# A change to a kernel

A Trainium2 kernel in Tile. Each change is traced through the code before it is run; then its result is given, and at the end why.

## The inputs

From the reference program:

~~~python
kernel_name = 'mk_seq_preln_d1_jaxref_r4_b75da5'
~~~

The reference program's inputs, by name, type and shape:

~~~text
L0_attn_x: float32 [4, 2048, 256]
L0_attn_Wq: float32 [256, 256]
L0_attn_bq: float32 [256]
L0_attn_Wk: float32 [256, 256]
L0_attn_bk: float32 [256]
L0_attn_Wv: float32 [256, 256]
L0_attn_bv: float32 [256]
L0_attn_Wo: float32 [256, 256]
L0_attn_bo: float32 [256]
L0_attn_prior_lambda: float32 []
L0_ffn_wqkv: float32 [2, 256, 1536]
L0_ffn_q_scale: float32 [2, 64]
L0_ffn_k_scale: float32 [2, 64]
L0_ffn_wo: float32 [2, 512, 256]
L0_ffn_ln_g: float32 [2, 256]
L0_ffn_ln_b: float32 [2, 256]
L0_ffn_w1: float32 [2, 256, 1364]
L0_ffn_b1: float32 [2, 1364]
L0_ffn_w2: float32 [2, 682, 256]
L0_ffn_b2: float32 [2, 256]
~~~

## The kernel

This version passes the check below. Parts that the changes do not touch are left out, as marked.

~~~python
from contextlib import ExitStack
from functools import partial
import numpy as np
import concourse.bass as bass
import concourse.tile as tile
from concourse import mybir
from concourse._compat import with_exitstack
F32 = mybir.dt.float32
F32R = mybir.dt.float32r
BF16 = mybir.dt.bfloat16
AF = mybir.ActivationFunctionType
ALU = mybir.AluOpType
AX = mybir.AxisListType
PSUM = bass.MemoryType.PSUM
DRAM = bass.MemoryType.DRAM
P = 128
SHIFT = (0, 112), (112, P - 1)
D = 256
B, N = 4, 2048
NC = N // P
QT = 512
NQT = N // QT
NH, HD = 16, 16
VS = HD + 1
VW = NH * VS + 16
K1 = 3 * HD
HALF = P // 2
# ... lines 28 to 42 stand in the diff
INNER = LH * LD
HID = 682
FULL = HID // P
TAIL = HID - FULL * P
TB = 64
NB = 2 * FULL + 1
EPS = 1e-5
SLOTS, FETCH_AT = 32, -70
AT = {
    "spread": (-20, -11, -8),
    "product": (-1, 5, 22),
# ... lines 54 to 89 left out
    for at in (0, 2 * P):
# ... lines 91 to 102 left out
    half = np.arange(0, LD, 2, dtype=np.float32)
# ... lines 104 to 112 left out
class Timetable:
    def __init__(self):
        self.runs = {}
        self.slot = 0
    def put(self, slot, piece):
        self.runs.setdefault(slot, []).append(piece)
    def add(self, gen, start, stride=1):
        def piece():
            steps = next(gen, self)
            if steps is not self:
                self.put(self.slot + (steps or stride), piece)
        self.put(start, piece)
    def run(self, until=None):
        while self.runs and (until is None or self.slot < until):
            for piece in self.runs.pop(self.slot, []):
# ... lines 128 to 152 left out
):
    nc = tc.nc
    batches = x.shape[0]
    cp = ctx.enter_context(tc.tile_pool(name="const", bufs=1))
    small = ctx.enter_context(tc.tile_pool(name="small", bufs=4))
    dp = ctx.enter_context(tc.tile_pool(name="dram", bufs=1, space=DRAM))
# ... lines 159 to 164 left out
    lw, b1s, b2s, tables = [], [], [], []
    for l in range(DEPTH):
        w = {key: [P, 2, 2 * INNER] for key in "qkv"}
        w["wo"] = [P, 2, 4 * D]
        w["w1"] = [P, 2, 2 * NB * P]
        w["w2"] = [P, 2, (FULL + 1) * D]
        lw.append({key: dp.tile(v, F32, tag=f"{key}{l}", name=f"{key}{l}") for key, v in w.items()})
# ... lines 172 to 178 stand in the diff
            for _ in range(3):
                yield
        def staged(width, name):
            return wp.tile([P, width], F32, tag="s", name=f"s_{name}")
        def store(s, dst, at, name):
            width = s.shape[1]
            h = wp.tile([P, width], F32R, tag="h", name=f"h_{name}", bufs=1)
            low = wp.tile([P, width], F32R, tag="l", name=f"l_{name}", bufs=1)
            nc.gpsimd.tensor_copy(h, s)
            nc.gpsimd.tensor_tensor(low, s, h.bitcast(F32), ALU.subtract)
            yield from landing()
            load(dst[:, 0, at : at + width], h.bitcast(F32))
            load(dst[:, 1, at : at + width], low.bitcast(F32))
        for l in range(DEPTH):
# ... lines 193 to 196 left out
            lb = wp.tile([P, 2, 2], F32, tag="lb", name=f"lb{l}")
            sc = wp.tile([P, 2, LD], F32, tag="sc", name=f"sc{l}")
# ... lines 199 to 214 left out
            for i, key in enumerate("qkv"):
                for k in range(2):
# ... lines 217 to 221 left out
                    yield from landing()
                    yield from store(s, w[key], k * INNER, name)
                    yield
            for i in range(2):
# ... lines 226 to 230 left out
                yield from landing()
                yield from store(s, w["wo"], 2 * i * D, f"wo{l}{i}")
                yield
            half = LD // 2
            for c in range(0, NC, 2):
# ... lines 236 to 239 left out
                yield from landing()
# ... lines 241 to 251 left out
                yield from landing()
                load(tables[l][:, c : c + 2], tb)
                yield
            for k in range(2):
                rows = l_w1[l, k * P : (k + 1) * P, :]
                for at, n in ((0, 3), (3, 2), (FULL, 3), (FULL + 3, 2), (2 * FULL, 1)):
                    name = f"w1{l}{k}{at}"
                    s = staged(n * P, name)
                    if n > 1:
                        i, first = divmod(at, FULL)
                        first = i * HID + first * P
                        load(s, rows[:, first : first + n * P])
# ... lines 264 to 267 left out
                    for _ in range(3):
                        yield from landing()
                    yield from on_pe()
                    ps = psum(f"b1_{name}")
                    for i in range(n):
                        nc.tensor.matmul(
                            ps[:, i : i + 1], s[:, i * P : (i + 1) * P], lb[:, 1, k : k + 1],
                            start=True, stop=True,
# ... lines 276 to 281 stand in the diff
                    yield
            for i in range(0, FULL + 1, 2):
                name = f"w2{l}{i}"
                s = staged(2 * D, name)
                n = min(2, FULL - i)
                load(
                    s[:, : n * D].rearrange("p (k f) -> p k f", f=D),
# ... lines 289 to 294 left out
                yield from landing()
                yield from store(s, w["w2"], i * D, name)
# ... lines 297 to 300 left out
    def norm_stats(parts, name, pinned=False):
        n = len(parts)
        mv = small.tile([P, n, 2], F32, tag=f"mv{n}", name=f"mv_{name}")
        for i, pieces in enumerate(parts):
            st = small.tile([P, len(pieces), 6], F32, tag=f"st{len(pieces)}", name=f"st_{name}_{i}")
            for j, piece in enumerate(pieces):
                stats = nc.vector.bn_stats(st[:, j, :], piece)
                if pinned:
                    tc.keep_in_program_order(stats)
            nc.vector.bn_aggr(mv[:, i, :], st)
        var = small.tile([P, n], F32, tag=f"var{n}", name=f"var_{name}")
        nc.vector.tensor_copy(var, mv[:, :, 1])
        rstd = small.tile([P, n], F32, tag=f"rstd{n}", name=f"rstd_{name}")
        inverse_root(rstd, var, EPS, ALU.add)
        return mv, rstd
# ... lines 316 to 330 stand in the diff
        return rows(t)[4 * g * P : (4 * g + 4) * P, :].rearrange("(c p) d -> p c d", p=P)
    def kept(key):
        return [
            dp.tile([NC, P, D], F32, tag=f"{key}{b}", name=f"{key}{b}") for b in range(batches)
        ]
    x1s, fs = kept("x1"), [kept(f"f{l}") for l in range(DEPTH)]
    def attention():
        with ExitStack() as es:
            lp = es.enter_context(tc.tile_pool(name="lw", bufs=2))
            qp = es.enter_context(tc.tile_pool(name="ap", bufs=2))
            vp = es.enter_context(tc.tile_pool(name="av", bufs=1))
            ep = es.enter_context(tc.tile_pool(name="ae", bufs=8))
            kp = es.enter_context(tc.tile_pool(name="ak", bufs=1))
# ... lines 344 to 354 stand in the diff
                t = xp.tile([P, 4, D], F32, tag="x", name=f"x{b}_{g}")
                queue.dma_start(t, chunks(x[b].rearrange("(c p) d -> c p d", p=P), g))
                return t
            x_first = hp.tile([P, NC, D], F32, tag="oall", name="x_first")
            def load_first(g):
                nc.sync.dma_start(
                    x_first[:, 4 * g : 4 * g + 4], group(x[0].rearrange("(c p) d -> c p d", p=P), g)
                )
            lead_in = es.enter_context(ExitStack())
            lead_in.enter_context(
# ... lines 365 to 378 left out
            def split_w(i):
                s = staged_w.pop(i)
# ... lines 381 to 394 left out
            scratch_v = {b: dp.tile([NC, P, VW], F32, tag=f"sv{b}", name=f"sv{b}") for b in range(1, batches)}
# ... lines 396 to 404 left out
            def other_operands():
                q1.extend(operand(f"q1{i}", QT) for i in range(2, Q_BUFS))
                q2.append(operand("q20", N // 2))
                k2.extend(operand(f"k2{i}", QT, 1.0) for i in range(Q_BUFS))
                k1.append(operand("k11", N // 2))
                kds.append(operand("kd1", QT))
                q2.append(operand("q21", N // 2))
            k2, q2 = [], []
            ins = {}
            def first_stats(g):
# ... lines 415 to 421 left out
                nc.vector.tensor_scalar(var, mv[:, :, 1], EPS, None, ALU.add)
# ... lines 423 to 426 left out
            def first_scaled(g, eng):
                scaled(eng, x_first[:, 4 * g : 4 * g + 4], *ins.pop(g))
            stacks = [
                [
                    [dp.tile([8, K1, N], F32, tag=f"sm{i}{m}{b}", name=f"sm{i}{m}_{b}") for m in range(2)]
                    for i in range(2)
                ]
                for b in range(batches)
            ]
            stacks_d = [
                [dp.tile([8, K1, N // 2], F32, tag=f"sd{m}{b}", name=f"sd{m}_{b}") for m in range(2)]
# ... lines 438 to 448 stand in the diff
            def normed(b, g, xt):
                mv = small.tile([P, 4, 2], F32, tag="mv4", name=f"mv_a{b}_{g}")
                for i in range(4):
                    st = small.tile([P, 1, 6], F32, tag="st1", name=f"st_a{b}_{g}_{i}")
                    nc.vector.bn_stats(st[:, 0, :], xt[:, i])
                    nc.vector.bn_aggr(mv[:, i, :], st)
# ... lines 455 to 457 left out
                nc.vector.tensor_scalar(var, mv[:, :, 1], EPS, None, ALU.add)
# ... lines 459 to 465 left out
                yield from turned(b, g, xt)
            def scaled(eng, xt, neg, rstd):
                for i in range(4):
                    eng.tensor_scalar(
                        xt[:, i], xt[:, i], neg[:, i : i + 1], rstd[:, i : i + 1], ALU.add, ALU.mult
                    )
            def turned(b, g, xt):
# ... lines 473 to 476 left out
                for k in range(2):
                    yield from on_pe()
                    ps = psum(f"xt_{b}_{g}_{k}")
                    for i in range(4):
                        nc.tensor.transpose(
                            ps[:, i * P : (i + 1) * P], xt[:, i, k * P : (k + 1) * P], ident
                        )
                    yield from behind()
# ... lines 485 to 490 stand in the diff
                        stack[:, at * HD : (at + 1) * HD, cols],
                        part[a],
                    )
            def f32r_parts(part, full, name):
                nc.gpsimd.tensor_copy(part[:, 0], full)
                nc.gpsimd.tensor_tensor(part[:, 1], full, part[:, 0].bitcast(F32), ALU.subtract)
            def project_qk(b, i, m, g, given=None):
                name = f"{b}_{i}_{m}_{g}"
                yield from on_pe()
# ... lines 500 to 510 stand in the diff
                    nc.scalar.activation(given[0], ps, AF.Identity, bias=bias)
                    nc.vector.scalar_tensor_tensor(
# ... lines 513 to 521 stand in the diff
                    return
                part = qp.tile([P, 2, QT], F32R, tag="part", name=f"part_{name}", bufs=PART)
                f32r_parts(part, full, name)
                fillers.put(
                    fillers.slot + 4,
                    partial(
                        store, nc.sync, stacks[b][i][m], slice(g * QT, (g + 1) * QT),
# ... lines 529 to 532 left out
            def differences(b, m, i):
                name = f"{b}_{m}_{i}"
                left, right = keys.pop((m, 2 * i)), keys.pop((m, 2 * i + 1))
                part = qp.tile([P, 2, QT], F32R, tag="part", name=f"partd_{name}", bufs=PART)
                nc.gpsimd.tensor_tensor(right, right, left, ALU.subtract)
                f32r_parts(part, right, name)
# ... lines 539 to 544 left out
            def first_tiles():
                def halves(t):
                    return [t[:, a] for a in range(2)]
                for n in range(2):
                    yield halves(qp.tile([P, 2, QT], F32R, tag="part", name=f"first_p{n}", bufs=PART))
# ... lines 550 to 554 left out
                yield [lp.tile([P, QT], F32R, tag="s", name=f"first_s{a}") for a in range(2)]
            def first_differences(i, given):
                left, right = keys.pop((0, 2 * i)), keys.pop((0, 2 * i + 1))
                nc.vector.tensor_tensor(right, right, left, ALU.subtract)
                nc.vector.tensor_copy(given[0], right)
                nc.vector.tensor_tensor(given[1], right, given[0].bitcast(F32), ALU.subtract)
            def hand_over(dst, halves, at, parts, of):
                for half in halves:
                    for n, a in enumerate(of):
                        first = half * HALF + n * HD
                        nc.sync.dma_start(
                            dst[first : first + HD, at : at + QT].bitcast(F32),
                            parts[a][:HD].bitcast(F32),
                        )
            def keep(queue, stack, g, parts, of):
                for at, a in enumerate(of):
                    queue.dma_start(
                        stack[:, at * HD : (at + 1) * HD, g * QT : (g + 1) * QT],
                        parts[a].bitcast(F32),
                    )
            def by_head(t):
                return t[:, : NH * VS].rearrange("p (h d) -> p h d", d=VS)
            def project_v(b, g, pair):
                c = 4 * g + 2 * pair
# ... lines 579 to 591 stand in the diff
                else:
                    ts = [
                        vp.tile([P, VW], F32, tag="v", name=f"v_{b}_{c + i}", bufs=V_BUFS) for i in range(2)
                    ]
                    vs[b, c], vs[b, c + 1] = ts
                for t in ts:
                    nc.gpsimd.memset(by_head(t)[:, :, HD:], 1.0)
                    nc.gpsimd.memset(t[:, NH * VS :], 0.0)
                yield from behind()
                for i in range(2):
                    dst = by_head(ts[i])[:, :, :HD]
                    src = ps[:, i * D : (i + 1) * D].rearrange("p (h d) -> p h d", d=HD)
                    bias = bv_sb.rearrange("p (h d) -> p h d", d=HD)
                    if b:
                        nc.vector.tensor_tensor(dst, src, bias, ALU.add)
# ... lines 607 to 612 stand in the diff
            def load_v(b, c):
                t = vs[b, c] = vp.tile([P, VW], F32, tag="v", name=f"v_{b}_{c}", bufs=V_BUFS)
                nc.sync.dma_start(t, scratch_v[b][c])
            def projections(b, parts):
                ahead = {}
                if "first" in parts:
                    ahead[0] = load_x(b, 0)
                    yield 12
                for g in range(4):
                    if "first" in parts:
                        xt = ahead.pop(g)
                        if g < 3:
                            ahead[g + 1] = load_x(b, g + 1)
                        yield from normed(b, g, xt)
                        for i in range(2):
                            yield from project_qk(b, i, 0, g)
                    if "second" in parts:
                        for i in range(2):
                            yield from project_qk(b, i, 1, g)
                    if "v" in parts:
                        for pair in range(2):
                            yield from project_v(b, g, pair)
                    if g % 2:
                        for m in range(2):
                            if ("first", "second")[m] in parts:
                                yield from differences(b, m, g // 2)
# ... lines 639 to 641 left out
            def load_halves(dst, src, starts, n):
                for half, at in enumerate(starts):
# ... lines 644 to 646 left out
            def load_piece(dst, piece, i, turn):
                h, at = divmod(piece, NQT)
                if h < batches * NH:
                    of, m, r = own_stack(stacks, h)
                    first = (at * QT + turn * P) % N
                    load_halves(dst[piece % Q_BUFS], of[i][m][r], (first, first), QT)
# ... lines 653 to 661 left out
            def in_band(first, at):
                off = at * P - (REACH - 1)
                lo, hi = max(first, off), min(first + QT, off + BAND)
                return lo - first, hi - first, lo - off, hi - off
            tops = {}
            def by_band(qc, kt):
                at = WIDE + kt * QT - qc * P
                first = WIDE - (REACH - 1)
                return wide[:, at : at + QT] if first - QT < at < first + BAND else None
            mores, pairs = {}, {}
            def chunk(u):
                return (u + TURN) % NC
            def apart(u, half):
                return any(by_band(chunk(u), 2 * half + i) is not None for i in range(2))
            def in_pair(u, right):
                return sorted(range(2), key=lambda half: apart(u, half) == bool(right))
            def pair_of_products(u, right):
                h = u // NC
                for ahead in (h, h + 1):
                    if ahead not in tops:
                        tops[ahead] = small.tile([P, NC, 4], F32, tag="tops", name=f"tops_{ahead}")
                        nc.gpsimd.memset(tops[ahead], LOWEST)
                for half in in_pair(u, right):
                    rows = half_rows(half)
                    if right and not apart(u, half):
# ... lines 687 to 693 stand in the diff
                    )
            def tile_max(u, right, half):
                ps = pairs.pop((u, right, half))
                qc, kt = chunk(u), 2 * half + right
                top = tops[u // NC][:, qc, kt : kt + 1]
                prior = by_band(qc, kt)
                if prior is None:
                    nc.vector.tensor_reduce(top, ps, AX.X, ALU.max)
                else:
# ... lines 703 to 717 stand in the diff
                    neg.rearrange("p a c -> p (a c)"), tops.pop(h), AX.X, ALU.max, negate=True
                )
                yield
                part = small.tile([P, 2, 2, NC // 2], F32R, tag="negp", name=f"negp_{h}")
                nc.vector.tensor_copy(part[:, :, 0], neg)
                yield
                nc.vector.tensor_tensor(part[:, :, 1], neg, part[:, :, 0].bitcast(F32), ALU.subtract)
# ... lines 725 to 752 left out
            def score_pair(s, n):
                h, kc = divmod(s, NC)
                for j in tiles_of(s)[n]:
                    rows = half_rows(j // 2)
                    ps = sums[s, j] = psum(f"s2_{s}_{j}")
# ... lines 758 to 761 left out
                    )
            def add_priors(s, n):
                for j in tiles_of(s)[n]:
                    if by_dve(s, j):
                        lo, hi, blo, bhi = prior_of(s, j)
                        ps = sums[s, j]
                        nc.vector.tensor_tensor(ps[:, lo:hi], ps[:, lo:hi], band[:, blo:bhi], ALU.add)
# ... lines 769 to 774 stand in the diff
                if kc == 0:
                    accs[h] = pacc.tile([P, QT], F32, tag="acc", name=f"acc_{h}")
                acc = accs[h]
                for j in range(NQT):
                    nc.tensor.matmul(
                        acc[32 * j : 32 * j + 32, :], vs[b, kc][:, own * VS : own * VS + 32],
                        es_.pop((s, j)), start=kc == 0, stop=kc == NC - 1,
                    )
            def kept_sums(h):
                o = outs[h] = op.tile([P, QT], F32, tag="o", name=f"o_{h}")
                acc, half = accs.pop(h), QT // 2
# ... lines 786 to 795 left out
            def normalize(h):
# ... lines 797 to 799 left out
                o = outs.pop(h).rearrange("p (c d) -> p c d", d=32)
# ... lines 801 to 806 left out
            def residual(b):
                last = b == batches - 1
                queue = nc.sync if last else nc.gpsimd
                x1s_ = {}
                def fetch(g):
                    t = x1s_[g] = load_x(b, g, queue, apart_by_four)
                    add = partial(
                        nc.gpsimd.tensor_tensor,
                        t, t, bo_sb.unsqueeze(1).to_broadcast([P, 4, D]), ALU.add,
                    )
                    if last:
                        tc.keep_in_program_order(add())
                    else:
                        fillers.put(fillers.slot + 6, add)
                if not last:
# ... lines 822 to 824 left out
                for n in range(8):
                    g, k = divmod(n, 2)
                    if k == 0:
                        oTs.append([
# ... lines 829 to 831 left out
                    yield from on_pe()
                    ps = psum(f"oT_{b}_{g}_{k}")
# ... lines 834 to 837 left out
                            ident,
                        )
                    yield from behind()
                    by_chunk = ps.rearrange("p (c j t) -> p c j t", c=4, j=4)
                    high, rest = (
                        oTs[g][a][:, k].rearrange("p (j c t) -> p c j t", c=4, j=4) for a in range(2)
                    )
# ... lines 845 to 850 stand in the diff
                for g in range(4):
                    x1 = x1s_.pop(g)
                    oT = oTs[g]
# ... lines 854 to 871 stand in the diff
                        yield 2
                        st = small.tile([P, 1, 6], F32, tag="st1", name=f"st_f{b}_{g}_{i}")
                        nc.vector.bn_stats(st[:, 0, :], x1[:, i])
                        nc.vector.bn_aggr(mv[:, i, :], st)
                    var = small.tile([P, 4], F32, tag="var4", name=f"var_f{b}_{g}")
                    rstd = small.tile([P, 4], F32, tag="rstd4", name=f"rstd_f{b}_{g}")
                    nc.vector.tensor_scalar(var, mv[:, :, 1], EPS, None, ALU.add)
# ... lines 879 to 882 left out
                    if not last:
                        yield
                    for i in range(4):
                        if last:
                            nc.scalar.activation(f[:, i], x1[:, i], AF.Identity, bias=neg[:, i : i + 1])
                            nc.scalar.activation(f[:, i], f[:, i], AF.Copy, scale=rstd[:, i : i + 1])
                        else:
                            nc.gpsimd.tensor_scalar(
                                f[:, i], x1[:, i], neg[:, i : i + 1], rstd[:, i : i + 1],
                                ALU.add, ALU.mult,
                            )
                    queue.dma_start(apart_by_four(fs[0][b], g), f)
                    if g < 2:
                        if last:
                            fetch(g + 2)
                        else:
                            fillers.put(fillers.slot + 5, partial(fetch, g + 2))
# ... lines 900 to 971 left out
            first = WIDE - (REACH - 1)
            nc.gpsimd.memset(wide[:, :first], 0.0)
            nc.gpsimd.memset(wide[:, first + BAND :], 0.0)
            nc.vector.tensor_copy(wide[:, first : first + BAND], band)
            units = NH * NC
            total = batches * units
            fillers, end, sums_end = Timetable(), iter(()), iter(())
            active = [0]
            def counted(gen):
                active[0] += 1
                yield from gen
                active[0] -= 1
            def when_quiet(gen):
                for steps in gen:
                    yield steps
                    while active[0]:
# ... lines 988 to 1003 stand in the diff
            transfers = es.enter_context(ExitStack())
            transfers.enter_context(tc.manual_schedule(engines={mybir.EngineType.Pool, mybir.EngineType.SP}))
            for t in range(total + LEAD + 4):
                if t == total:
                    transfers.close()
                h, at = divmod(t, NC)
                if at == (LOAD_AT if h else SECOND) and h + 1 < batches * NH:
                    load_keys(h + 1)
                if at == WEIGHTS_AT and 0 < h < batches * NH:
                    load_weights(h)
                if t % 4 == 1:
                    load_piece(q1, t // 4 + AHEAD, 0, TURN)
                if (t - LEAD) % 4 == 1 and t - LEAD > -4 * AHEAD:
                    load_piece(k2, (t - LEAD) // 4 + AHEAD, 1, 0)
                for step in ORDER if t >= LEAD else FIRST:
                    what, u = step.rstrip("'"), t - step.count("'")
# ... lines 1020 to 1039 stand in the diff
                                both_max(u, half)
                        if what == "m" and u % NC == NC - 1:
                            end = negated(u // NC)
                    elif what in "FE":
                        fill(t, int(what == "E"))
                    elif not 0 <= s < total:
                        continue
                    elif what in "AB":
                        score_pair(s, int(what == "B"))
                    elif what[0] == "b":
                        add_priors(s, int(what == "bB"))
                    elif what[0] == "x":
                        weights(s, in_turn(s)[int(what[1])])
                    else:
                        weigh(s)
                s = t - LEAD - 1
                b, at = divmod(s - (NH - 1) * NC, NH * NC)
                if 0 <= at < NC and 0 <= b < batches - 1:
                    load_v(b + 1, at)
            phase["at"] = None
            fillers.run()
    def local_layers():
        with ExitStack() as es:
            def pool(name, bufs, **kwargs):
                return es.enter_context(
                    tc.tile_pool(name=name, bufs=bufs, reuse_waits="tile", **kwargs)
                )
            w1p, tp, fp, wp, w2p = (
                pool("fw1", 1), pool("ft", 2), pool("f", 1), pool("fw", 2), pool("fw2", 1)
            )
            pp, pq = pool("fp", 6, space=PSUM), pool("fpq", 2, space=PSUM)
            def psum(name):
                banks = pq if name.startswith("qkv_") else pp
                return banks.tile([P, 512], F32, tag="ps", name=name)
# ... lines 1074 to 1077 left out
            def load(l, keys):
                for key in keys:
                    src = lw[l][key]
                    p = w1p if key in "qkv" else w2p
                    t = p.tile(list(src.shape), F32R, tag=f"w{key}", name=f"w{key}_{l}")
# ... lines 1083 to 1092 left out
            def each(f, n):
                return [partial(f, i) for i in range(n)]
            def fetch(l, b, g):
# ... lines 1096 to 1100 left out
                first = 4 * g * P - 1
                if g:
                    nc.sync.dma_start(
                        sh, flat[first : first + 4 * P, P:].rearrange("(c p) d -> p c d", p=P)
# ... lines 1105 to 1115 left out
            def project(at, l, b, c):
# ... lines 1117 to 1119 left out
                def start():
# ... lines 1121 to 1124 left out
                    ps = m["hps"] = psum(f"ht_{name}").rearrange("p (k t) -> p k t", t=P)[:, :2]
# ... lines 1126 to 1136 left out
                def product(i):
                    wt = ws[l, "qkv"[i]].rearrange("p a (k f) -> p a k f", k=2)
                    ps = m["ps", i] = psum(f"qkv_{name}_{i}")
                    dense(
                        ps,
                        [[m["ht"][a][:, k] for a in range(2)] for k in range(2)],
                        [[wt[:, a, k] for a in range(2)] for k in range(2)],
                    )
                put(at, "product", each(product, 3))
# ... lines 1146 to 1159 left out
                def square_sum(i):
                    nc.vector.tensor_reduce(
                        m["ss"][:, i * LH : (i + 1) * LH], m["sq", i], AX.X, ALU.add
                    )
                def rotate(i):
                    r4 = s["r"][:, i].rearrange("p h (s d) -> p h s d", s=2)
                    t4 = m["t", i].rearrange("p h (s d) -> p h s d", s=2)
                    for half, op in ((0, ALU.subtract), (1, ALU.add)):
# ... lines 1168 to 1187 left out
            def attend(at, l, b, c):
# ... lines 1189 to 1193 left out
                def turn(i):
                    flat = s["r"][:, i].rearrange("p h d -> p (h d)")
                    ps = psum(f"{'qk'[i]}t_{name}")
# ... lines 1197 to 1220 left out
                def product(pair):
                    ps = m["ps", pair] = psum(f"sim_{name}_{pair}").rearrange(
                        "p (a t) -> p a t", a=2
                    )
                    for par in range(2):
                        for part in range(2):
                            nc.tensor.matmul(
                                ps[:, par, :width], q[:, par, pair, :],
                                kst[:, par, part, windows, pair, :], start=part == 0, stop=part == 1,
                            )
                def masked(pair):
                    if pair == 0:
                        s["p"] = wp.tile([P, LH, 2 * P], F32, tag="sim", name=f"sim_{name}")
                        for key in ("top", "sums", "inv"):
                            m[key] = small.tile([P, LH], F32, tag=f"l{key}", name=f"{key}_{name}")
                    for par in range(2):
                        h = 2 * pair + par
                        nc.vector.tensor_tensor_reduce(
                            s["p"][:, h, :width], m["ps", pair][:, par, :width], masks, 1.0,
                            3.0 * MASKED, ALU.add, ALU.max, m["top"][:, h : h + 1],
# ... lines 1241 to 1263 left out
                put(at, "sim", each(product, 4))
# ... lines 1265 to 1267 left out
            def gather(at, l, b, c):
# ... lines 1269 to 1272 left out
                def turn(pair):
                    ps = m["ps", pair] = psum(f"pT_{name}_{pair}").rearrange(
# ... lines 1275 to 1283 left out
                def copied(pair):
                    pT = m["pT", pair] = wp.tile(
# ... lines 1286 to 1289 left out
                def weigh(half):
                    if half == 0:
                        m["po"] = psum(f"po_{name}").rearrange("p (a t) -> p a t", a=4)
# ... lines 1293 to 1307 left out
                def high_o():
                    m["oT"] = [
                        wp.tile([P, 4, P], F32R, tag=f"oT{i}", name=f"oT{i}_{name}", bufs=1)
# ... lines 1311 to 1313 left out
                def out_product():
                    wt = ws[l, "wo"].rearrange("p a (k f) -> p a k f", k=4)
                    m["lo"] = psum(f"lo_{name}")[:, :D]
                    dense(
# ... lines 1318 to 1321 left out
                def add():
                    own = fgs[l, b, c // 4][:, c % 4, :]
                    nc.vector.tensor_tensor(own, own, m["lo"], ALU.add)
                    state.pop((l, b, c - 1), None)
                put(at, "out", [high_o, lambda: low(m["oT"][1], m["po"], m["oT"][0]), out_product, add])
            def glu(at, l, b, g):
                name = f"{l}_{b}_{g}"
                m = {}
                def shift():
                    f = m["f"] = fgs[l, b, g]
                    sh = m["sh"] = wp.tile([P, 4, P], F32, tag="shg", name=f"shg_{name}", bufs=1)
                    if g:
                        before = fgs.pop((l, b, g - 1))
# ... lines 1335 to 1345 left out
                def normed(i):
                    if i == 0:
                        m["hn"] = [
                            wp.tile([P, 4, P], F32, tag="gate", name=f"hn{k}_{name}", bufs=FULL + 1)
                            for k in range(2)
                        ]
                    for k, src in enumerate((m["f"][:, i, :P], m["sh"][:, i, :])):
# ... lines 1353 to 1357 left out
                def turn(k):
                    if k == 0:
                        m["ht"] = [
                            wp.tile([P, 2, QT], F32R, tag=f"gt{i}", name=f"gt{i}_{name}", bufs=1)
                            for i in range(2)
                        ]
                    ps = m["t", k] = psum(f"hnt_{name}_{k}")
# ... lines 1365 to 1374 left out
                order = list(range(FULL, NB)) + list(range(FULL))
                def expand(n):
                    w1 = ws[l, "w1"].rearrange("p a (k c f) -> p a k c f", k=2, f=P)
                    ps = m["ps", n] = psum(f"w1_{name}_{order[n]}")
                    dense(
# ... lines 1380 to 1384 left out
                def gate(i):
                    t = wp.tile([P, QT], F32, tag="gate", name=f"gate_{name}_{i}", bufs=FULL + 1)
# ... lines 1387 to 1389 left out
                    gates.append(t)
                def gelu():
                    tail = wp.tile([P, QT], F32, tag="res", name=f"gatel_{name}")
# ... lines 1393 to 1395 left out
                    gates.append(tail)
# ... lines 1397 to 1399 left out
                def middle(i):
                    t = gates[i]
                    if i < FULL:
                        nc.vector.scalar_tensor_tensor(
                            t, m["ps", FULL + 1 + i], b1[:, i : i + 1], t, ALU.add, ALU.mult
# ... lines 1405 to 1407 left out
                def high_m(i):
                    mid = m["mid", i] = [
                        wp.tile([P, QT], F32R, tag=f"mid{a}", name=f"mid{a}_{name}_{i}")
# ... lines 1411 to 1422 left out
                def contract(i):
                    w2 = ws[l, "w2"].rearrange("p a (k f) -> p a k f", k=FULL + 1)
                    mid = m["mid", i]
                    if i == 0:
                        m["sum"] = [
                            psum(f"w2{n}_{name}").rearrange("p (a d) -> p a d", a=2)
                            for n in range(2)
                        ]
                    for t in range(4):
                        tok = slice(t * P, (t + 1) * P)
                        ps = m["sum"][t // 2][:, t % 2, :]
                        if i < FULL:
                            dense(
                                ps, [[a[:, tok] for a in mid]], [[w2[:, a, i] for a in range(2)]],
                                first=i == 0 and t % 2 == 0, last=False,
# ... lines 1438 to 1448 left out
                def before(i):
                    c = slice(2 * i, 2 * i + 2)
                    res = m["res", i] = wp.tile([P, 2, D], F32, tag="res", name=f"res_{name}_{i}")
                    nc.gpsimd.tensor_tensor(
                        res, m["f"][:, c, :], b2s[l].unsqueeze(1).to_broadcast([P, 2, D]), ALU.add
                    )
                    if l == DEPTH - 1:
                        x1 = wp.tile([P, 2, D], F32, tag="shg", name=f"x1_{name}_{i}", bufs=1)
                        nc.sync.dma_start(x1, group(x1s[b], g)[:, c, :])
                        nc.gpsimd.tensor_tensor(res, res, x1, ALU.add)
                def after(i):
                    c, res = slice(2 * i, 2 * i + 2), m["res", i]
                    nc.vector.tensor_tensor(res, res, m["sum"][i], ALU.add)
# ... lines 1462 to 1469 left out
            steps = [(l, b, c) for l in range(DEPTH) for b in range(batches) for c in range(NC)]
            for step, (l, b, c) in enumerate(steps):
                at = SLOTS * (step + 1)
                if b == 0 and c == 0:
                    if l:
                        tt.put(at + AT["spread"][0], partial(load, l, ("q", "k", "v")))
                    tt.put(at + AT["turn"][0], partial(load, l, ("wo",)))
                    tt.put(at + AT["stats"][0] - 20, partial(load, l, ("w1", "w2")))
                if c % 4 == 0:
                    tt.put(max(0, at + FETCH_AT), partial(fetch, l, b, c // 4))
# ... lines 1480 to 1487 left out
def arrange(inputs):
# ... lines 1489 to 1495 left out
    arrays = {
# ... lines 1497 to 1500 left out
        "wqkvo": np.stack([attn(f"W{n}").T for n in "qkvo"]),
# ... lines 1502 to 1516 left out
def kernel(**inputs):
    import concourse.bacc as _bacc
    from concourse.bass_utils import run_bass_kernel_spmd as _run
    arrays = arrange(inputs)
    nc = _bacc.Bacc("TRN2", target_bir_lowering=False, num_devices=1)
    args = [
        nc.dram_tensor(f"in_{k}", v.shape, mybir.dt.from_np(v.dtype), kind="ExternalInput").ap()
        for k, v in arrays.items()
    ]
    args.append(nc.dram_tensor("out_0", (B, N, D), F32, kind="ExternalOutput").ap())
    with tile.TileContext(nc) as tc:
        encoder_kernel(tc, *args)
    r = _run(nc, [{f"in_{k}": v for k, v in arrays.items()}], core_ids=[0])
    return r.results[0]["out_0"]
~~~

## The check

Each version is built for the chip and then run in the instruction-level simulator with its race detector on. The run must end, and the outputs must be finite and agree with the reference within bounds. A version can fail by a data race, a semaphore race, a deadlock, NaN or inf, wrong values, a read of memory that it has not written, or a refusal by the build. The simulator fills memory that was never written with NaN and refuses most reads of bytes that still belong to an earlier tile. Tile gives a tile its slot at its first write; tiles of one tag take their slots in the order in which the code first writes them, while other ready work may be reordered; a deadlock over slots is found when the kernel is built.

## Change 1, to the kernel above

~~~diff
--- before.py
+++ after.py
@@ -28,15 +28,17 @@
 Q1, K2 = (0, 0, 1), (0, 1, 0)
 LEAD = 22
 LOAD_AT, WEIGHTS_AT, AHEAD = 2, 7, 5
-ORDER = "m' R A F r dR bA x0 B E L bB x2 W' dL x1 x3".split()
-FIRST = "m' R r dR bA L bB F dL E x3".split()
-BETWEEN = "bA", "bB", "dL", "x3"
+ORDER = "x3' R A F m' dR1 x2' r x0 B bA L E x1 W' dR2 bB dL1 dL2".split()
+FIRST = "m' R r dR1 dR2 bA L bB F dL1 dL2 E".split()
+BETWEEN = "bA", "dR2", "bB", "dL2"
+SUMS = "R", "dR1"
+THIRDS, BANKS = 3, 7
 PROJECT_AT, STRIDE, XT_BUFS = 60, 1, 4
 REACH = 60
 BAND = P + 2 * (REACH - 1)
 WIDE = QT
 SECOND, TURN = 12, 8
-PART, FULLS, MORE, P1 = 2, 4, 2, 3
+PART, FULLS, MORE = 2, 4, 2
 Q_BUFS, V_BUFS = 6, NC + 2
 LOWEST = -3.0e38
 DEPTH, LH, LD = 2, 8, 64
@@ -172,7 +174,7 @@
         b1s.append(cp.tile([P, NB], F32, tag=f"b1{l}", name=f"b1{l}"))
         b2s.append(cp.tile([P, D], F32, tag=f"b2{l}", name=f"b2{l}"))
         tables.append(dp.tile([P, NC, 4, LD], F32, tag=f"td{l}", name=f"td{l}"))
-    def prepare_layers(wp, psum, on_pe, behind):
+    def prepare_layers(wp, psum, release, on_pe, behind):
         def load(dst, src):
             nc.sync.dma_start(dst, src)
         def landing():
@@ -276,6 +278,7 @@
                         )
                     yield from behind()
                     nc.vector.tensor_tensor(b1[:, at : at + n], b1[:, at : at + n], ps[:, :n], ALU.add)
+                    release(f"b1_{name}")
                     nc.gpsimd.tensor_scalar(s, s, lb[:, 0, k : k + 1], None, ALU.mult)
                     yield
                     yield from store(s, w["w1"], (k * NB + at) * P, name)
@@ -316,15 +319,20 @@
     def evacuate(h, l, ps):
         nc.scalar.copy(h, ps)
         nc.vector.tensor_tensor(l, ps, h.bitcast(F32), ALU.subtract)
-    def dense(ps, lefts, rights, last=True, first=True):
+    def dense_products(ps, lefts, rights, last=True, first=True):
         n = len(lefts)
+        products = []
         for k in range(n):
             (lh, ll), (rh, rl) = lefts[k], rights[k]
             for i, (a, c) in enumerate(((lh, rh), (lh, rl), (ll, rh))):
-                nc.tensor.matmul(
-                    ps, a, c, start=first and k == 0 and i == 0,
+                products.append(partial(
+                    nc.tensor.matmul, ps, a, c, start=first and k == 0 and i == 0,
                     stop=last and k == n - 1 and i == 2,
-                )
+                ))
+        return products
+    def dense(*args, **kwargs):
+        for product in dense_products(*args, **kwargs):
+            product()
     def rows(t):
         return t.rearrange("c p d -> (c p) d")
     def group(t, g):
@@ -344,11 +352,14 @@
             op = es.enter_context(tc.tile_pool(name="ao", bufs=2))
             hp = es.enter_context(tc.tile_pool(name="ah", bufs=1))
             xp = es.enter_context(tc.tile_pool(name="ax", bufs=2))
-            p1 = es.enter_context(tc.tile_pool(name="p1", bufs=P1, space=PSUM))
-            p2 = es.enter_context(tc.tile_pool(name="p2", bufs=7 - P1, space=PSUM))
+            pp = es.enter_context(tc.tile_pool(name="pp", bufs=1, space=PSUM))
             pacc = es.enter_context(tc.tile_pool(name="pa", bufs=1, space=PSUM))
+            free, taken = list(range(BANKS)), {}
             def psum(name):
-                return p2.tile([P, 512], F32, tag="ps", name=name)
+                i = taken[name] = free.pop(0)
+                return pp.tile([P, 512], F32, tag=f"ps{i}", name=name)
+            def release(name):
+                free.append(taken.pop(name))
             def apart_by_four(t, g):
                 return t.rearrange("(j g) p d -> g p j d", g=4)[g]
             def load_x(b, g, queue=nc.gpsimd, chunks=group):
@@ -438,11 +449,21 @@
                 for b in range(batches)
             ]
             xts, keys = {}, {}
-            phase = {"at": None, "taken": False}
-            def on_pe():
-                while phase["at"] is not None and (phase["at"] or phase["taken"]):
+            phase = {"at": None, "taken": False, "open": False}
+            def on_pe(more=False):
+                while phase["at"] is not None and (
+                    phase["at"] or phase["taken"] or (phase["open"] and not more)
+                ):
                     yield 1
                 phase["taken"] = True
+            def in_thirds(products):
+                n = len(products) // THIRDS
+                phase["open"] = True
+                for i, product in enumerate(products):
+                    if i and i % n == 0 and phase["at"] is not None and not phase["early"]:
+                        yield from on_pe(more=True)
+                    product()
+                phase["open"] = False
             def behind():
                 while phase["at"] == 0:
                     yield 1
@@ -485,6 +506,7 @@
                     nc.scalar.copy(t[0][:, k], ps)
                     yield 1
                     nc.vector.tensor_tensor(t[1][:, k], ps, t[0][:, k].bitcast(F32), ALU.subtract)
+                    release(f"xt_{b}_{g}_{k}")
             def store(queue, stack, cols, part, parts):
                 for at, a in enumerate(parts):
                     queue.dma_start(
@@ -500,11 +522,11 @@
                 ps = psum(f"pqk_{name}")
                 xT = xts[b, g]
                 feats = slice(m * P, (m + 1) * P)
-                dense(
+                yield from in_thirds(dense_products(
                     ps,
                     [[w[:, a, i, k, feats] for a in range(2)] for k in range(2)],
                     [[xT[a][:, k] for a in range(2)] for k in range(2)],
-                )
+                ))
                 yield from behind()
                 bias = bqk_sb[:, i, m : m + 1]
                 if given:
@@ -513,9 +535,11 @@
                         given[1], ps, bias, given[0].bitcast(F32), ALU.add, ALU.subtract
                     )
                     if not i:
+                        release(f"pqk_{name}")
                         return
                 full = qp.tile([P, QT], F32, tag="full", name=f"full_{name}", bufs=FULLS)
                 nc.scalar.activation(full, ps, AF.Identity, bias=bias)
+                release(f"pqk_{name}")
                 if i:
                     keys[m, g] = full
                 if given:
@@ -579,13 +603,15 @@
                 xT = xts[b, g]
                 yield from on_pe()
                 ps = psum(f"pv_{b}_{c}")
+                products = []
                 for i in range(2):
                     tok = slice((2 * pair + i) * P, (2 * pair + i + 1) * P)
-                    dense(
+                    products += dense_products(
                         ps[:, i * D : (i + 1) * D],
                         [[xT[a][:, k, tok] for a in range(2)] for k in range(2)],
                         [[w[:, a, 2, k, :] for a in range(2)] for k in range(2)],
                     )
+                yield from in_thirds(products)
                 if b:
                     both = vp.tile([P, 2, VW], F32, tag="vst", name=f"vst_{b}_{c}", bufs=2)
                     ts = [both[:, i] for i in range(2)]
@@ -607,6 +633,7 @@
                     else:
                         nc.scalar.copy(dst, src)
                         nc.gpsimd.tensor_tensor(dst, dst, bias, ALU.add)
+                release(f"pv_{b}_{c}")
                 if b:
                     nc.sync.dma_start(scratch_v[b][c : c + 2].rearrange("c p d -> p c d"), both)
                 yield
@@ -687,7 +714,7 @@
                         keys = kds[h % 2][rows, :]
                     else:
                         keys = k1[h % 2][rows, right * QT : (right + 1) * QT]
-                    ps = pairs[u, right, half] = p1.tile([P, QT], F32, tag="s1", name=f"s1_{u}_{right}{half}")
+                    ps = pairs[u, right, half] = psum(f"s1_{u}_{right}{half}")
                     nc.tensor.matmul(
                         ps, q1[u // 4 % Q_BUFS][rows, u % 4 * P : (u % 4 + 1) * P], keys,
                         start=True, stop=True,
@@ -703,15 +730,18 @@
                     nc.vector.tensor_tensor_reduce(
                         ps, ps, prior, 1.0, LOWEST, ALU.add, ALU.max, top
                     )
+                release(f"s1_{u}_{right}{half}")
             def positive(u, half):
                 more = mores[u, half] = ep.tile([P, QT], F32, tag="more", name=f"more_{u}_{half}", bufs=MORE)
                 nc.scalar.activation(more, pairs.pop((u, 1, half)), AF.Relu)
+                release(f"s1_{u}_1{half}")
             def both_max(u, half):
                 ps, more = pairs.pop((u, 0, half)), mores.pop((u, half))
                 nc.vector.tensor_tensor_reduce(
                     more, ps, more, 1.0, LOWEST, ALU.add, ALU.max,
                     tops[u // NC][:, chunk(u), 2 * half : 2 * half + 1],
                 )
+                release(f"s1_{u}_0{half}")
             def negated(h):
                 neg = small.tile([P, 2, NC // 2], F32, tag="neg", name=f"neg_{h}")
                 nc.vector.tensor_reduce(
@@ -769,6 +799,7 @@
             def weights(s, j):
                 e = es_[s, j] = ep.tile([P, QT], F32, tag="e", name=f"e_{s}_{j}")
                 nc.scalar.activation(e, sums.pop((s, j)), AF.Exp)
+                release(f"s2_{s}_{j}")
             def weigh(s):
                 h, kc = divmod(s, NC)
                 b, own = divmod(h, NH)
@@ -845,6 +876,7 @@
                     nc.scalar.copy(high, by_chunk)
                     yield 1
                     nc.vector.tensor_tensor(rest, by_chunk, high.bitcast(F32), ALU.subtract)
+                    release(f"oT_{b}_{g}_{k}")
                 if last:
                     fetch(0)
                     fetch(1)
@@ -854,18 +886,21 @@
                     for i in (0, 2):
                         yield from on_pe()
                         ps = psum(f"ao_{b}_{g}_{i}")
+                        products = []
                         for n in range(2):
                             tok = slice((i + n) * P, (i + n + 1) * P)
-                            dense(
+                            products += dense_products(
                                 ps[:, n * D : (n + 1) * D],
                                 [[oT[a][:, k, tok] for a in range(2)] for k in range(2)],
                                 [[w[:, a, 3, k, :] for a in range(2)] for k in range(2)],
                             )
+                        yield from in_thirds(products)
                         yield from behind()
                         nc.vector.tensor_tensor(
                             x1[:, i : i + 2], x1[:, i : i + 2],
                             ps.rearrange("p (c f) -> p c f", c=2), ALU.add,
                         )
+                        release(f"ao_{b}_{g}_{i}")
                     queue.dma_start(apart_by_four(x1s[b], g), x1)
                     mv = small.tile([P, 4, 2], F32, tag="mv4", name=f"mv_f{b}_{g}")
                     for i in range(4):
@@ -988,16 +1023,16 @@
                         yield 1
             fillers.add(projections(0, ("v",)), 0)
             fillers.add(projections(0, ("second",)), 2 * SECOND)
-            fillers.add(when_quiet(prepare_layers(lp, psum, on_pe, behind)), 2 * (LEAD + 4), 2)
+            fillers.add(when_quiet(prepare_layers(lp, psum, release, on_pe, behind)), 2 * (LEAD + 4), 2)
             for b in range(batches):
                 if b:
                     fillers.add(
                         counted(projections(b, ("first", "second", "v"))),
                         2 * ((b - 1) * units + PROJECT_AT), STRIDE,
                     )
-                fillers.add(counted(residual(b)), 2 * ((b + 1) * units + LEAD + 3))
+                fillers.add(residual(b), 2 * ((b + 1) * units + LEAD + 3))
             def fill(t, at):
-                phase["at"], phase["taken"] = at, False
+                phase["at"], phase["taken"], phase["early"] = at, False, t < LEAD
                 fillers.run(2 * t + at + 1)
             lead_in.close()
             es.enter_context(tc.manual_schedule(engines={mybir.EngineType.PE, mybir.EngineType.Activation, mybir.EngineType.DVE}))
@@ -1020,20 +1055,20 @@
                     s = u - LEAD
                     if what in BETWEEN:
                         next(end, None)
-                    if what in ("R", "dR"):
+                    if what in SUMS:
                         done, at = divmod(t - LEAD - 1, NC)
                         if what == "R" and at == 0 and 0 < done <= batches * NH:
                             sums_end = kept_sums(done - 1)
                         next(sums_end, None)
-                    if what in "RLrm" or what in ("dR", "dL"):
+                    if what in "RLrm" or what[0] == "d":
                         if not 0 <= u < total:
                             continue
                         if what in "RL":
                             pair_of_products(u, int(what == "R"))
                         for half in range(2):
                             if apart(u, half):
-                                if what[0] == "d":
-                                    tile_max(u, int(what == "dR"), half)
+                                if what[0] == "d" and int(what[2]) == 1 + (half and apart(u, 0)):
+                                    tile_max(u, int(what[1] == "R"), half)
                             elif what == "r":
                                 positive(u, half)
                             elif what == "m":
~~~

### Trace

1. The hunks in order.
- Constants: `ORDER`, `FIRST` and `BETWEEN` change. `SUMS`, `THIRDS = 3` and `BANKS = 7` are new, and `P1` goes.
- `prepare_layers` takes `release` and calls it after the `b1_` add.
- `dense` becomes `dense_products` plus a loop.
- PSUM pools `p1` and `p2` become `pp`, with tags `ps0`..`ps6` at bufs=1. `psum` pops a number from `free` and `release` returns it.
- `phase["open"]`, `on_pe(more)` and `in_thirds` are new.
- `release` follows the last reader of the xt, pqk, pv, s1, s2, oT and ao tiles.
- pqk, pv and ao products go through `in_thirds`.
- `residual(b)` loses `counted`, and `fill` sets `phase["early"]`.
- `dR` and `dL` split into `dR1/dR2` and `dL1/dL2`.

2. Split steps: is each `tile_max` still issued once? The test is `int(what[2]) == 1 + (half and apart(u, 0))`. Half 0 gives 1. Half 1 gives 1 if half 0 is not apart, and 2 otherwise. With both apart (chunk 7), half 0 goes at `dR1` and half 1 at `dR2`. Each is served once.

3. `BETWEEN` has four names, each occurring once in `ORDER` and once in `FIRST`, so `next(end)` is still called four times a trip. `kept_sums` advances at `R` and `dR1`, both before `W'`, so the old `acc` is read before `weigh` opens the next one. `x3'` and `x2'` come before `W'`, so `es_` holds all four entries.

4. Accumulation: do the thirds break a PSUM group? `start` falls only on product 0 of each 6-product group. The second group of pv and ao clears the bank's bits only after the first group is complete. Matmuls issued in between go to other tags, hence other banks. The Trainium skill's PSUM page puts the clear at bank × quadrant, so the sums stand.

5. Bank count at `F` in a steady trip. Each chunk's own band touches at least one half, so at most one half is not apart. Live banks are one s2 tile for `x2'`, at most one carried L tile, two R tiles and two A tiles: six. One filler tile makes seven, which equals `BANKS`. Could a second filler be live? `turned` and the oT part hold a bank from E into the next F. A different generator placed earlier in that F slot could call `psum` first, and `free.pop(0)` would meet an empty list. Whether two generators align that way depends partly on left-out lines, so this is possible only.

6. Operands: the `release` calls add no instructions, and the matmul operands are unchanged. For pqk with `given`, both paths release exactly once. `phase["early"]` is read only after `phase["at"] is not None`, that is, inside a `fill`, which sets it. These close.

7. Timing of `residual(0)`. It starts at slot 2·(256+22+3) = 562, which is F of t=281. The oT part has eight rounds. Each allocates at F, copies at E, and subtracts at the next F, where the next round begins. The last subtraction falls at F289, if the left-out lines add no yield.

8. The ao part, new version. There are 12 products with n = 4, so `on_pe(more=True)` comes at i=4 and i=8, and the tile takes three F phases. For g=0, the first tile runs F289–F291 with its add at E291. The second runs F292–F294 with its add at E294. Then `yield 2` four times reaches E298, and `if not last: yield` reaches F299, where `nc.gpsimd.tensor_scalar(f[:, i], x1[:, i], ...)` is issued. So g=0 ends at F299, g=1 at F309, g=2 at F319 and g=3 at F329. In the old version each ao tile took one F, so the ends were F295, F301, F307 and F313.

9. Who else uses these tiles? `load_x` makes `xp.tile([P, 4, D], F32, tag="x")` from a pool with `bufs=2`. `residual` holds its `x1` in that tag, and `projections` takes its `xt` from the same tag. `projections(2, ...)` is added at 2·(256+60) = slot 632, F of t=316, and its first act is `ahead[0] = load_x(b, 0)`, by default on `nc.gpsimd`.

10. Tag "x" by first write: residual g=0, g=1, then g=2 (fetched at slot F299+5), g=3 (F309+5 slots, about t=311), then the batch 2 load at F316. With two slots, g=2 follows g=0 and g=3 follows g=1. The batch 2 load therefore needs g=2 or g=3 released. In the old version the last use of g=2 was emitted at F307, before t=316, so the load was safe.

11. In the new version, is g=2 finished when the load is issued? Its store `queue.dma_start(apart_by_four(x1s[b], g), x1)` comes at E314, but its `bn_stats` run to E318 and its Pool `tensor_scalar` reads come at F319. g=3 comes later still. So at F316 the load waits for a slot whose release needs Pool instructions emitted after it.

12. Could Pool run those later instructions first? `transfers.enter_context(tc.manual_schedule(engines={... Pool, ... SP}))` holds Pool to emission order until `t == total`. The DMA load sits in the Pool stream, and the issuing engine does the semaphore wait, as the Trainium skill's DMA page says of waits before dispatch. The load waits for g=2's Pool reads at F319, and those stand behind the load. That is a cycle over slots.

13. Could the count be too long? Any further yield, or contention with another filler, only moves the g=2 reads later. Contention is now more likely: without `counted`, `when_quiet` no longer pauses `prepare_layers` during `residual`, so its `b1_` tiles also compete for F. The load's slot 632 is fixed by `PROJECT_AT`. The three-trip gap therefore does not shrink.

14. Weighing. The bank-list exhaustion of step 5 is possible and would stop construction, but it needs a chance alignment. The cycle on tag "x" follows from the printed counts: the thirds stretch `residual(0)` past the start of `projections(2)`, and Pool is held in order. The forecast is a deadlock over the slots of tag "x", found at build.

Verdict before the run: it deadlocks (chance of passing: 17 in 100).

### Result

The version deadlocked.

~~~text
DeadlockException: Deadlock detected!
Tile x2_0_13144 (needed by I-13145, InstDMACopy from kernel.py::367) is waiting for a slot of tag 'x' of pool 'ax' (bufs=2); all of that tag's slots are held by x0_2_12548, x0_3_12992.
Tile s2_300_1_13425 (needed by I-13426, InstMatmult from kernel.py::788) is waiting for a slot of tag 'ps5' of pool 'pp' (bufs=1); all of that tag's slots are held by s1_321_00_13383.
If the tiles on a line above must be live at the same time, raise bufs= for their tag or give some of them another tag.
  line 1562, in kernel: with tile.TileContext(nc) as tc:
~~~

## Trying a fix

Steps 7 to 12 found this fault. `x2_0` is the load that `projections(2)` issues at t=316 with `PROJECT_AT` 60; `x0_2` and `x0_3` are groups 2 and 3 of `residual(0)`, whose last Pool reads stand behind it. The wait of `s2_300_1` follows. The start must move past both releases.

~~~diff
--- before.py
+++ after.py
@@ -34,5 +34,5 @@
 SUMS = "R", "dR1"
 THIRDS, BANKS = 3, 7
-PROJECT_AT, STRIDE, XT_BUFS = 60, 1, 4
+PROJECT_AT, STRIDE, XT_BUFS = 80, 1, 4
 REACH = 60
 BAND = P + 2 * (REACH - 1)
~~~

The first load moves to t=336 and the second to t=342, past the counted end F329 with room for contention. Projections of about 120 trips would end near trip 200 of the batch, before `load_piece` first wants the next batch near 236. The risks are left-out yields that lengthen them, and a new alignment of fillers that empties `free` or parks a `b1_` bank in `when_quiet`. No tile grows, so space stays the same. Chance of passing: 70 in 100.

The patched version passed the check.

The run confirms that moving the start from 60 to 80 removes the deadlock; the patched version was not run on a chip. The patch cures the fault by a margin of trips and leaves the order unenforced. It takes 20 trips from the slack before the next batch's pieces are wanted, for batch 1 too, whose start has no residual before it. The try's "past both releases" asks more than the slots do: by the count, the first load needs only the release of group 2 (F319), and the second load, six trips later, needs that of group 3 (F329). The end F329, the 120 trips and trip 200 rest on left-out lines, and the pass confirms none of them.

## Why change 1 failed

The deciding rule comes from the message and the code: tag `x` has two slots, and Pool, under `manual_schedule`, keeps emission order, so when both slots are held, a later tile's load on Pool may not be emitted ahead of the last Pool readers of both holders: at least one holder must be free without any Pool instruction behind the load. Before the change a shorter residual, with one PE turn per `ao` tile, protected the same fixed start.

On a chip. The build stops while the instructions are being ordered, so no program exists and nothing reaches a chip.

The trace in hindsight. Steps 7 to 12 decided it, and the message bears out the overlap but not the exact trip F319, which rested on left-out lines.

Step 13 is too broad in "`when_quiet` no longer pauses `prepare_layers` during `residual`": `counted(projections(...))` still raises `active`, so during an overlap with projections the pause remains. Step 2 names only chunk 7 as having both halves apart; by the printed `by_band`, chunk 8 has both apart too, and the split serves it in the same way.

Step 5's empty `free` list did not stop the failing build, which got as far as the slot deadlock. The patched version leaves `psum` and `release` as they were, and it passed.

To carry over. When a change makes one generator take more turns, recompute its end against every fixed start slot of another generator that shares a pool tag with it, above all where a manually scheduled engine keeps emission order.
